# A change to a kernel

A Trainium2 kernel in Tile for eight cores. Each change is traced through the code before it is run; then its result is given, and at the end why.

## The inputs

The reference program's inputs, by name, type and shape, before any split over the cores:

~~~text
x: bfloat16 [8, 512, 32, 32]
L0_conv_gn_w: bfloat16 [512]
L0_conv_gn_b: bfloat16 [512]
L0_conv_qkv_w: bfloat16 [1536, 512]
L0_conv_qkv_b: bfloat16 [1536]
L0_conv_proj_w: bfloat16 [512, 512]
L0_conv_proj_b: bfloat16 [512]
L1_conv_gn_w: bfloat16 [512]
L1_conv_gn_b: bfloat16 [512]
L1_conv_wq: bfloat16 [512, 512]
L1_conv_bq: bfloat16 [512]
L1_conv_wk: bfloat16 [512, 512]
L1_conv_bk: bfloat16 [512]
L1_conv_wv: bfloat16 [512, 512]
L1_conv_bv: bfloat16 [512]
L1_conv_wp: bfloat16 [512, 512]
L1_conv_bp: bfloat16 [512]
~~~

## The kernel

This version passes the check below. Parts that the changes do not touch are left out, as marked.

~~~python
import contextlib
import ml_dtypes
import numpy as np
from concourse import mybir
import concourse.bass as bass
from concourse.replica_groups import get_cc_xor_peer_info
from concourse.kernels.custom_comms.mesh import tile_mesh_allgather_device
F32 = mybir.dt.float32
BF16 = mybir.dt.bfloat16
I32 = mybir.dt.int32
I16 = mybir.dt.int16
ALU = mybir.AluOpType
ACTF = mybir.ActivationFunctionType
AX = mybir.AxisListType
EN = mybir.EngineType
G8 = [list(range(8))]
MAGIC = 12582912.0
EPS = 1e-5
R_LO, R_HI = 1e-30, 1e20
BLK = 256
NB = 4
BLOCKS = [256] * 4
SENDS = [(b, (c, c + 1)) for b in range(3) for c in (0, 2)] + [(3, (c,)) for c in range(4)]
UNITS = [(j, n0) for j in range(4) for n0 in range(0, 1024, 256)]
STEPS = [(u, s2) for u in UNITS for s2 in range(4)]
def input_shard_spec():
    c8 = ("core_a", "core_b", "hbm")
    return {
        "x": (c8, None, None, None),
        "L1_conv_wk": (None, c8),
        "L1_conv_wp": (c8, None),
    }
class Consts:
    pass
def setup_consts(tc, pool):
    nc = tc.nc
    K = Consts()
    idn = np.eye(128, dtype=np.float32)
    grp = np.kron(np.eye(8, dtype=np.float32), np.ones((16, 16), dtype=np.float32)) / 16.0
    K.tab = pool.tile([128, 256], F32, name="ctab")
# ... lines 41 to 44 left out
    K.idb = pool.tile([128, 128], BF16, name="idb")
# ... lines 46 to 51 left out
    K.tab2 = pool.tile([128, 134], F32, name="ctab2")
# ... lines 53 to 56 left out
    K.onesb = pool.tile([128, 128], BF16, name="onesb")
    K.onesf = pool.tile([128, 128], F32, name="onesf")
    K.e0 = pool.tile([128, 128], BF16, name="e0")
    K.grph = pool.tile([128, 128], F32, name="grph")
    nc.gpsimd.tensor_scalar(K.grph[:], K.grp, 0.5, None, op0=ALU.mult)
    return K
def fill_consts(tc, K):
    nc = tc.nc
    nc.gpsimd.dma_start(out=K.tab2[:], in_=K.tab2_src[:, :])
    nc.gpsimd.memset(K.onesb[:], 1.0)
    nc.gpsimd.memset(K.onesf[:], 1.0)
    nc.gpsimd.memset(K.e0[:], 0.0)
    nc.gpsimd.memset(K.e0[0:1, :], 1.0)
def gather_stats(tc, sp, st, n, tag):
    allst = sp.tile([128, 8, 2 * n], F32, name=f"allst{tag}")
    tile_mesh_allgather_device(tc, allst[:], st[:], "R p f -> S p R f", replica_groups=G8)
    return allst
def quant_params(tc, K, sp, ps, allst, n, tag):
    nc = tc.nc
    w = 2 * n
    red = sp.tile([128, w], F32, name=f"red{tag}")
    nc.vector.tensor_reduce(red[:], allst[:].rearrange("p r f -> p f r"), axis=AX.X, op=ALU.max)
    pt = ps.tile([128, 512], F32, name="pt", tag="ps")
    nc.tensor.transpose(pt[0:w, 0:128], red[:], K.idf)
    gm = sp.tile([w, 1], F32, name=f"gm{tag}")
    nc.vector.tensor_reduce(gm[:], pt[0:w, 0:128], axis=AX.X, op=ALU.max)
    yield
    pb = ps.tile([128, 512], F32, name="pb", tag="ps")
# ... lines 85 to 89 left out
    scale = sp.tile([128, n], F32, name=f"scale{tag}")
    inv = sp.tile([128, n], F32, name=f"inv{tag}")
    hi = sp.tile([128, n], F32, name=f"hi{tag}")
# ... lines 93 to 95 left out
    zr = sp.tile([128, n], F32, name=f"zr{tag}")
    lo = sp.tile([128, n], F32, name=f"lo{tag}")
# ... lines 98 to 102 left out
def group_affine_fast(tc, K, sp, pg, stats, avg, w, b, tag):
# ... lines 104 to 114 left out
    mean = sp.tile([128, 4], F32, name=f"mean{tag}")
    m2 = sp.tile([128, 4], F32, name=f"m2{tag}")
    var = sp.tile([128, 4], F32, name=f"var{tag}")
    mw = sp.tile([128, 4], F32, name=f"mw{tag}")
    rstd = sp.tile([128, 4], F32, name=f"rstd{tag}")
    sc = sp.tile([128, 4], F32, name=f"gsc{tag}")
    bi = sp.tile([128, 4], F32, name=f"gbi{tag}")
# ... lines 122 to 131 left out
def global_minmax(tc, K, sp, ps, st, n, tag):
    nc = tc.nc
    w = 2 * n
    allst = sp.tile([128, 8, w], F32, name=f"allst{tag}")
    tile_mesh_allgather_device(tc, allst[:], st[:], "R p f -> S p R f", replica_groups=G8)
    red = sp.tile([128, w], F32, name=f"red{tag}")
    nc.vector.tensor_reduce(red[:], allst[:].rearrange("p r f -> p f r"), axis=AX.X, op=ALU.max)
    pt = ps.tile([128, 512], F32, name="pt", tag="ps")
    nc.tensor.transpose(pt[0:w, 0:128], red[:], K.idf)
    gm = sp.tile([w, 1], F32, name=f"gm{tag}")
    nc.vector.tensor_reduce(gm[:], pt[0:w, 0:128], axis=AX.X, op=ALU.max)
    dg = sp.tile([w, w], F32, name=f"dg{tag}")
    nc.vector.tensor_scalar(dg[:], K.idf[0:w, 0:w], gm[:, 0:1], 0.0, op0=ALU.mult, op1=ALU.max)
    pb = ps.tile([128, 512], F32, name="pb", tag="ps")
    nc.tensor.matmul(pb[:, 0:w], lhsT=K.onesf[0:w, :], rhs=dg[:], start=True, stop=True)
    mm = sp.tile([128, w], F32, name=f"mm{tag}")
    nc.vector.tensor_copy(mm[:], pb[:, 0:w])
    scale = sp.tile([128, n], F32, name=f"scale{tag}")
    inv = sp.tile([128, n], F32, name=f"inv{tag}")
    hi = sp.tile([128, n], F32, name=f"hi{tag}")
# ... lines 152 to 154 left out
    zr = sp.tile([128, n], F32, name=f"zr{tag}")
# ... lines 156 to 159 left out
def group_affine(tc, K, sp, ps, mv, w, b, tag):
    nc = tc.nc
    pg = ps.tile([128, 512], F32, name="pg", tag="ps")
    nc.tensor.matmul(pg[:, 0:8], lhsT=K.grp, rhs=mv[:].rearrange("p t s -> p (t s)"), start=True, stop=True)
    gs = sp.tile([128, 4, 2], F32, name=f"gs{tag}")
    nc.vector.tensor_copy(gs[:], pg[:, 0:8].rearrange("p (t s) -> p t s", s=2))
    var = sp.tile([128, 4], F32, name=f"var{tag}")
# ... lines 167 to 169 left out
    rstd = sp.tile([128, 4], F32, name=f"rstd{tag}")
    nc.scalar.activation(rstd[:], var[:], ACTF.Exp, scale=-0.5)
    sc = sp.tile([128, 4], F32, name=f"gsc{tag}")
    bi = sp.tile([128, 4], F32, name=f"gbi{tag}")
# ... lines 174 to 177 left out
def body_safe(tc, ins, outs, K):
    safe = True
    nc = tc.nc
    PX = "s" if safe else "f"
    out = outs[0]
    PSUM = bass.MemoryType.PSUM
    big = tc.tile_pool(name=PX + "persist", bufs=1)
    with big as pp, tc.tile_pool(name=PX + "psc", bufs=2, space=PSUM) as psc, tc.tile_pool(
        name=PX + "ps", bufs=4, space=PSUM
    ) as ps:
        x1 = [pp.tile([128, 1024], F32, name=f"x1_{t}") for t in range(4)]
        fold = pp.tile([128, 8, 8, 64], BF16, name="fold")
        cols = pp.tile([128, 44], F32, name="cols")
        sm = pp
        st2 = pp.tile([128, 4, 2, 2], F32, name="st2")
        rall = pp.tile([128, 64], F32, name="rall")
        with tc.tile_pool(name=PX + "p1", bufs=1) as p1:
            xt = [p1.tile([128, 1024], BF16, name=f"xt{t}") for t in range(4)]
# ... lines 196 to 198 left out
            wn = [p1.tile([128, 4, 512], BF16, name=f"wn{i}") for i in range(3)]
# ... lines 200 to 204 left out
            vec = p1.tile([40, 128], BF16, name="vec")
# ... lines 206 to 223 left out
            vbc = p1.tile([128, 512], BF16, name="vbc")
# ... lines 225 to 228 left out
            pwn = p1.tile([128, 4, 512], BF16, name="pwn")
            nc.sync.dma_start(out=pwn[:], in_=ins["L0_conv_proj_w"].rearrange("(t p) c -> p t c", p=128))
            w1q = p1.tile([128, 4, 512], BF16, name="w1q")
            nc.sync.dma_start(out=w1q[:], in_=ins["L1_conv_wq"].rearrange("(t p) c -> p t c", p=128))
            w1v = p1.tile([128, 4, 512], BF16, name="w1v")
            nc.sync.dma_start(out=w1v[:], in_=ins["L1_conv_wv"].rearrange("(t p) c -> p t c", p=128))
            w1k = p1.tile([128, 4, 64], BF16, name="w1k")
            nc.sync.dma_start(out=w1k[:], in_=ins["L1_conv_wk"].rearrange("(t p) c -> p t c", p=128))
            w1p = p1.tile([64, 512], BF16, name="w1p")
            nc.sync.dma_start(out=w1p[:], in_=ins["L1_conv_wp"][:, :])
            pv = ps.tile([128, 512], BF16, name="pv", tag="ps")
# ... lines 240 to 242 left out
            bvec = p1.tile([128, 8], BF16, name="bvec")
            nc.scalar.copy(bvec[:], pv[:, 28:36])
            mv = sm.tile([128, 4, 2], F32, name="mv")
            for t in range(4):
                bs = p1.tile([128, 2, 6], F32, name=f"bs{t}")
# ... lines 248 to 250 left out
            m2 = sm.tile([128, 4], F32, name="m2")
# ... lines 252 to 254 left out
            h = [p1.tile([128, 1024], BF16, name=f"h{t}") for t in range(4)]
# ... lines 256 to 262 left out
            wT = [p1.tile([128, 4, 512], BF16, name=f"wT{i}") for i in range(3)]
            pT = p1.tile([128, 4, 512], BF16, name="pT")
            def transpose_w(dst, src, k, eng):
                pw = ps.tile([128, 512], BF16, name="pw", tag="ps")
                for j in range(4):
                    nc.tensor.transpose(pw[:, j * 128 : (j + 1) * 128], src[:, j, k * 128 : (k + 1) * 128], K.idb[:])
                if eng == "act":
                    nc.scalar.copy(dst[:, k, :], pw[:])
                else:
                    nc.vector.tensor_copy(dst[:, k, :], pw[:])
# ... lines 273 to 275 left out
            raw = [[p1.tile([128, 1024], BF16, name=f"raw{i}_{j}") for j in range(4)] for i in range(2)]
            st = sm.tile([128, 4], F32, name="stqk")
            for i in range(2):
                mx = p1.tile([128, 1024], BF16, name=f"mx{i}")
                mn = p1.tile([128, 1024], BF16, name=f"mn{i}")
                cb = (cqb, ckb)[i]
                for j in range(4):
                    pq = psc.tile([128, 1024], F32, name="pq", tag="sc")
# ... lines 284 to 306 left out
            escale = sm.tile([128, 1], F32, name="escale")
# ... lines 308 to 312 left out
            vraw = p1.tile([128, 8, 512], BF16, name="vraw")
            vmx = p1.tile([128, 512], BF16, name="vmx")
            vmn = p1.tile([128, 512], BF16, name="vmn")
            for s in range(8):
                pvv = ps.tile([128, 512], F32, name="pvv", tag="ps")
# ... lines 318 to 326 left out
            stv = sm.tile([128, 2], F32, name="stv")
# ... lines 328 to 330 left out
            q = [p1.tile([128, 1024], BF16, name=f"q{j}") for j in range(4)]
            kp = [p1.tile([128, 1024], BF16, name=f"kp{hd}") for hd in range(8)]
# ... lines 333 to 335 left out
            with tc.tile_pool(name=PX + "y", bufs=2) as yp:
                for j in range(4):
                    for i in (1, 0):
                        y = yp.tile([128, 1024], F32, name="y", tag="y")
# ... lines 340 to 346 left out
                va = p1.tile([128, 8, 8, 65], BF16, name="va")
                nc.gpsimd.memset(va[:, :, :, 64:65], 1.0)
                for s2 in range(4):
                    y = yp.tile([128, 1024], F32, name="y", tag="y")
# ... lines 351 to 363 left out
                w1pT = p1.tile([128, 4, 64], BF16, name="w1pT")
                pp_ = ps.tile([128, 512], BF16, name="pp_", tag="ps")
# ... lines 366 to 368 left out
                fmine = p1.tile([128, 8, 64], BF16, name="fmine")
                fbm = p1.tile([1, 2, 64], BF16, name="fbm")
                pf = ps.tile([128, 512], F32, name="pf", tag="ps")
                for kind in range(2):
                    L, R = ((w1q, w1k), (w1v, w1pT))[kind]
# ... lines 374 to 383 left out
                pf2 = ps.tile([128, 512], F32, name="pf2", tag="ps")
                for kind in range(2):
                    R = (w1k, w1pT)[kind]
# ... lines 387 to 398 left out
                fbp = p1.tile([128, 2, 64], BF16, name="fbp")
                fbg = p1.tile([128, 2, 8, 64], BF16, name="fbg")
# ... lines 401 to 405 left out
                pc = ps.tile([128, 512], F32, name="pc", tag="ps")
# ... lines 407 to 415 left out
                fcol = pp.tile([128, 8], F32, name="fcol")
                nc.vector.tensor_copy(fcol[:], pc[:, 0:8])
                nc.vector.tensor_tensor(fcol[:, 4:8], fcol[:, 4:8], cbp, op=ALU.add)
            with tc.tile_pool(name=PX + "att", bufs=2) as ap:
                PT = {}
                av = {}
                def scores_fast(u, s):
                    j, n = divmod(u, 2)
                    if s == 0:
                        PT[u] = ap.tile([128, 8, 2, 512], BF16, name="PT", tag="PT")
                    pq = psc.tile([128, 2, 512], F32, name="pq", tag="sc")
# ... lines 427 to 435 left out
                def scores_safe(u, c):
                    j, n = divmod(u, 2)
                    if c == 0:
                        PT[u] = ap.tile([128, 8, 2, 512], BF16, name="PT", tag="PT")
                    h2, tt = divmod(c, 4)
                    t = n * 4 + tt
                    pq = psc.tile([128, 1024], F32, name="pq", tag="sc")
# ... lines 443 to 451 left out
                def softmax_rows_T(pq, scale_ap, imm, dst):
                    rm = ap.tile([128, 1], F32, name="rm", tag="rm")
# ... lines 454 to 458 left out
                    pr = ap.tile([128, 1024], BF16, name="pr", tag="pr")
                    nc.scalar.activation(pr[:], pq[:], ACTF.Exp, bias=rm[:, 0:1], scale=scale_ap if imm is None else imm)
                    pt = ps.tile([128, 8, 128], BF16, name="ptr", tag="ps")
# ... lines 462 to 464 left out
                def av_chunk(u, c):
# ... lines 466 to 468 left out
                    if tt == 0:
                        av[u, h2] = ps.tile([128, 4, 65], F32, name="av", tag="ps")
                    a = av[u, h2]
                    for s in range(8):
# ... lines 473 to 478 left out
                        )
                asb = {}
                def av_norm(u, h2):
                    if h2 == 0:
                        asb[u] = ap.tile([128, 4, 2, 64], BF16, name="asb", tag="asb")
                    a = av[u, h2]
                    rr = rall[:, (u * 2 + h2) * 4 : (u * 2 + h2) * 4 + 4]
                    nc.vector.reciprocal(rr, a[:, :, 64])
                    nc.vector.tensor_tensor(asb[u][:, :, h2, :], a[:, :, 0:64], rr.unsqueeze(2).broadcast_to([128, 4, 64]), op=ALU.mult)
                def proj_unit(u):
                    j, n = divmod(u, 2)
                    pt = ps.tile([128, 512], BF16, name="pta", tag="ps")
                    for tt in range(4):
                        nc.tensor.transpose(pt[:, tt * 128 : (tt + 1) * 128], asb[u][:, tt].rearrange("p h c -> p (h c)"), K.idb[:])
                    aT = ap.tile([128, 512], BF16, name="aT", tag="aT")
                    nc.vector.tensor_scalar(aT[:], pt[:], sv[:, 0:1], None, op0=ALU.mult)
                    for o in range(4):
                        pj = ps.tile([128, 512], F32, name="pj", tag="ps")
                        nc.tensor.matmul(pj[:], lhsT=pT[:, j, o * 128 : (o + 1) * 128], rhs=aT[:], start=True, stop=True)
                        xs = x1[o][:, n * 512 : (n + 1) * 512]
                        if j < 3:
                            nc.vector.tensor_tensor(xs, pj[:], xs, op=ALU.add)
                        else:
                            nc.vector.scalar_tensor_tensor(xs, pj[:], 1.0, xs, op0=ALU.mult, op1=ALU.add, accum_out=st2[:, o, n, 0:1])
                            junk = ap.tile([128, 512], BF16, name="junk", tag="junk")
# ... lines 504 to 508 left out
                for u in range(9):
                    for c in range(8):
                        if u < 8:
                            sc_fn(u, c)
                        if u > 0:
                            av_chunk(u - 1, c)
                            if c in (3, 7):
                                av_norm(u - 1, c // 4)
                        if u > 1 and c == 1:
                            proj_unit(u - 2)
                proj_unit(7)
        mv1 = sm.tile([128, 4, 2], F32, name="mv1")
# ... lines 521 to 523 left out
        with tc.tile_pool(name=PX + "l1", bufs=1) as lp, tc.tile_pool(name=PX + "l1b", bufs=2) as lb:
            recv = [lp.tile([128, 8, 4, BLK], BF16, name=f"recv{b}") for b in range(NB)]
            h1 = [lp.tile([128, 1024], BF16, name=f"h1_{t}") for t in range(4)]
# ... lines 527 to 533 left out
            g = [lp.tile([128, 1024], BF16, name=f"g{t}") for t in range(4)]
            for i in range(4):
                pq = psc.tile([128, 1024], F32, name="pq", tag="sc")
# ... lines 537 to 549 left out
            vp = lp.tile([128, 8, 512], BF16, name="vp")
            for m in range(8):
                pvv = ps.tile([128, 512], F32, name="pvv", tag="ps")
# ... lines 553 to 567 left out
            fl = lp.tile([128, 2 * NB + 2], F32, name="fl")
            def l1_scores(b):
                P1[b] = lb.tile([128, 8, BLK], BF16, name="P1", tag="P1")
                n0 = b * BLK
                if not safe:
                    for mq in range(2):
                        pq = psc.tile([128, 4, BLK], F32, name="pq", tag="sc")
# ... lines 575 to 585 left out
                else:
                    for nt in range(BLK // 128):
                        nn = n0 + nt * 128
                        pq = psc.tile([128, 1024], F32, name="pq", tag="sc")
# ... lines 590 to 598 left out
                        rm = lb.tile([128, 1], F32, name="rm", tag="rm")
                        nc.vector.tensor_reduce(rm[:], pq[:], axis=AX.X, op=ALU.max)
                        nc.vector.tensor_scalar(rm[:], rm[:], -SC1, None, op0=ALU.mult)
                        pr = lb.tile([128, 1024], BF16, name="pr", tag="pr")
                        nc.scalar.activation(pr[:], pq[:], ACTF.Exp, bias=rm[:, 0:1], scale=SC1)
                        pt = ps.tile([128, 8, 128], BF16, name="ptr", tag="ps")
# ... lines 605 to 607 left out
                f4 = lb.tile([128, 4, BLK], BF16, name="f4", tag="f4")
# ... lines 609 to 611 left out
                rinv[b] = (lb.tile([128, BLK], F32, name="rinv", tag="rinv"), f4)
            def l1_out(b):
                n0 = b * BLK
                ri, f4 = rinv[b]
                pz = ps.tile([128, 512], F32, name="pz", tag="ps")
                nc.tensor.matmul(pz[:, 0:BLK], lhsT=K.onesb[:], rhs=f4[:, 0], start=True, stop=True)
                nc.vector.reciprocal(ri[:], pz[:, 0:BLK])
                ot = lb.tile([128, 4, BLK], BF16, name="ot", tag="ot")
                for cc2 in range(2):
                    po = ps.tile([128, 2, BLK], F32, name="po", tag="ps")
# ... lines 622 to 627 left out
                    tmp = lb.tile([128, 2, BLK], F32, name="tmp", tag="tmp")
# ... lines 629 to 644 left out
def body_fast(tc, ins, outs, K):
    nc = tc.nc
    out = outs[0]
    PSUM = bass.MemoryType.PSUM
    with tc.manual_schedule(engines={EN.PE, EN.Activation, EN.DVE}), tc.tile_pool(name="persist", bufs=1) as pp, tc.tile_pool(
        name="psc", bufs=2, space=PSUM
    ) as psc:
        x1 = [pp.tile([128, 1024], F32, name=f"x1_{t}") for t in range(4)]
        fold = pp.tile([128, 8, 8, 64], BF16, name="fold")
        colsG = pp.tile([128, 8], F32, name="colsG")
        colsA = pp.tile([128, 8], F32, name="colsA")
        colsB = pp.tile([128, 24], F32, name="colsB")
        fcol = pp.tile([128, 8], F32, name="fcol")
        st2 = pp.tile([128, 4, 4, 2], F32, name="st2")
        rall = pp.tile([128, 64], F32, name="rall")
# ... lines 660 to 663 left out
        warm = pp.tile([128, 512], BF16, name="warm")
        nc.vector.memset(warm[:], 0.0)
        def warm_pe(n):
            pw = psc.tile([128, 1024], F32, name="pwarm", tag="sc")
            for _ in range(n):
                nc.tensor.matmul(pw[:, 0:512], lhsT=warm[:, 0:128], rhs=warm[:], start=True, stop=True)
        with tc.tile_pool(name="p1", bufs=1) as p1, tc.tile_pool(name="ring", bufs=17) as rp, contextlib.ExitStack() as stack:
            raw = [[p1.tile([128, 1024], BF16, name=f"raw{i}_{j}") for j in range(4)] for i in range(2)]
            vraw = p1.tile([128, 8, 512], BF16, name="vraw")
            q = [p1.tile([128, 1024], BF16, name=f"q{j}") for j in range(4)]
            kp = [p1.tile([128, 1024], BF16, name=f"kp{hd}") for hd in range(4)]
            va = p1.tile([128, 8, 8, 65], BF16, name="va")
            pT = p1.tile([128, 4, 512], BF16, name="pT")
            fmine = p1.tile([128, 8, 64], BF16, name="fmine")
            fbp = p1.tile([128, 2, 64], BF16, name="fbp")
            fbg = p1.tile([128, 2, 8, 64], BF16, name="fbg")
            def quant1(y, src, inv, eng="dve"):
                if eng == "act":
                    nc.scalar.activation(y, src, ACTF.Copy, scale=inv)
                else:
                    nc.vector.tensor_scalar(y, src, inv, None, op0=ALU.mult)
            def quant2(dst, y, lo, hi):
                nc.vector.tensor_scalar(dst, y, hi, lo, op0=ALU.min, op1=ALU.max)
            p0 = stack.enter_context(tc.tile_pool(name="p0", bufs=1))
            ap = stack.enter_context(tc.tile_pool(name="att", bufs=2))
            with tc.tile_pool(name="ps", bufs=4, space=PSUM) as ps:
                xt = [p0.tile([128, 1024], BF16, name=f"xt{t}") for t in range(4)]
# ... lines 691 to 693 left out
                wn = [p0.tile([128, 4, 512], BF16, name=f"wn{i}") for i in range(3)]
                wv_ = ins["L0_conv_qkv_w"].rearrange("(j h t c) k -> t h c j k", h=2, t=3, c=64)
                vecG = p0.tile([8, 128], BF16, name="vecG")
                vecA = p0.tile([8, 128], BF16, name="vecA")
                vecB = p0.tile([24, 128], BF16, name="vecB")
                qb = ins["L0_conv_qkv_b"].rearrange("(j h t c) -> t j h c", h=2, t=3, c=64)
                def load_rows(dst, i, r):
                    d = dst[i * 4 : i * 4 + 4, :]
                    if len(r.shape) == 3:
                        d = d.rearrange("p (h c) -> p h c", h=2)
                    nc.gpsimd.dma_start(out=d, in_=r)
                def row4(name):
                    return ins[name].rearrange("(a b) -> a b", b=128)
# ... lines 707 to 714 left out
                vbc = p0.tile([128, 512], BF16, name="vbc")
# ... lines 716 to 723 left out
                w1q = p0.tile([128, 4, 512], BF16, name="w1q")
                nc.sync.dma_start(out=w1q[:], in_=ins["L1_conv_wq"].rearrange("(t p) c -> p t c", p=128))
                w1k = p0.tile([128, 4, 64], BF16, name="w1k")
                nc.sync.dma_start(out=w1k[:], in_=ins["L1_conv_wk"].rearrange("(t p) c -> p t c", p=128))
                w1p = p0.tile([64, 512], BF16, name="w1p")
                nc.sync.dma_start(out=w1p[:], in_=ins["L1_conv_wp"][:, :])
                w1v = p0.tile([128, 4, 512], BF16, name="w1v")
                nc.sync.dma_start(out=w1v[:], in_=ins["L1_conv_wv"].rearrange("(t p) c -> p t c", p=128))
                pwn = p0.tile([128, 4, 512], BF16, name="pwn")
# ... lines 733 to 735 left out
                wT = [p0.tile([128, 4, 512], BF16, name=f"wT{i}") for i in range(3)]
                def transpose_w_pe(src, k):
                    pw = ps.tile([128, 512], BF16, name="pw", tag="ps")
                    for j in range(4):
                        nc.tensor.transpose(pw[:, j * 128 : (j + 1) * 128], src[:, j, k * 128 : (k + 1) * 128], K.idb[:])
                    return pw
                def transpose_w(dst, src, k):
                    pw = transpose_w_pe(src, k)
                    nc.scalar.copy(dst[:, k, :], pw[:])
                def transpose_vec(vec, n):
                    pv = ps.tile([128, 512], BF16, name="pv", tag="ps")
                    nc.tensor.transpose(pv[:, 0:n], vec[:], K.idb[0:n, 0:n])
                    return pv
                mv = pp.tile([128, 4, 2], F32, name="mv")
                junk = p0.tile([128, 1024], BF16, name="junk0")
                mvh = pp.tile([128, 2], F32, name="mvh")
                for t in (0, 2, 3):
                    bs = p0.tile([128, 2, 6], F32, name=f"bs{t}")
# ... lines 754 to 766 left out
                pg = ps.tile([128, 512], F32, name="pg", tag="ps")
# ... lines 768 to 793 left out
                h = [p0.tile([128, 1024], BF16, name=f"h{t}") for t in range(4)]
# ... lines 795 to 798 left out
                stp = pp.tile([128, 4, 4], F32, name="stp")
                nc.vector.memset(stp[:, 1:4:2, 3:4], 0.0)
                def minmax_tree(mx, mn, w, cx, cn):
                    while w > 256:
                        w //= 2
                        nc.vector.tensor_tensor(mx[:, 0:w], mx[:, 0:w], mx[:, w : 2 * w], op=ALU.max)
                        nc.vector.tensor_tensor(mn[:, 0:w], mn[:, 0:w], mn[:, w : 2 * w], op=ALU.min)
                    nc.vector.tensor_reduce(cx, mx[:, 0:w], axis=AX.X, op=ALU.max)
                    nc.vector.tensor_reduce(cn, mn[:, 0:w], axis=AX.X, op=ALU.min, negate=True)
                def project_qk(i, between):
                    mx = p0.tile([128, 1024], BF16, name="mx", tag="mx")
                    mn = p0.tile([128, 1024], BF16, name="mn", tag="mn")
                    cb = (cqb, ckb)[i]
                    for j in range(4):
                        r = raw[i][j]
                        if i == 0 and j == 3:
                            for n in range(2):
                                sl = slice(n * 512, n * 512 + 512)
                                ph = ps.tile([128, 512], F32, name="ph", tag="ps")
# ... lines 818 to 827 left out
                        pq = psc.tile([128, 1024], F32, name="pq", tag="sc")
# ... lines 829 to 845 left out
                vmx = p0.tile([128, 1024], BF16, name="vmx")
                vmn = p0.tile([128, 1024], BF16, name="vmn")
                vv = vraw[:].rearrange("p (a b) c -> p a (b c)", b=2)
                def q_transposes(j):
                    for k in ((0, 1), (2,), (3,), ())[j]:
                        transpose_w(wT[0], wn[0], k)
# ... lines 852 to 854 left out
                bvec = p0.tile([128, 8], BF16, name="bvec")
# ... lines 856 to 858 left out
                def v_transposes(j):
                    transpose_w(wT[2], wn[2], j)
                    if j == 2:
                        transpose_w(wT[2], wn[2], 3)
                project_qk(0, v_transposes)
                stqk = pp.tile([128, 4], F32, name="stqk")
                nc.vector.tensor_reduce(stqk[:], stp[:], axis=AX.X, op=ALU.max)
                allqk = gather_stats(tc, pp, stqk, 2, "qk")
                w1pT = p0.tile([128, 4, 64], BF16, name="w1pT")
                def v_mm(s, ks):
                    pq, sl = vps[s]
                    for k in ks:
                        nc.tensor.matmul(pq[:, sl], lhsT=h[k][:, s * 128 : (s + 1) * 128], rhs=wT[2][:, k, :], start=k == 0, stop=False)
                def v_bias(s):
                    pq, sl = vps[s]
                    nc.tensor.matmul(pq[:, sl], lhsT=K.e0[:], rhs=vbc[:], start=False, stop=True)
                vps = {}
                def v_alloc(s2):
                    pq = psc.tile([128, 1024], F32, name="pq", tag="sc")
                    for b in range(2):
                        vps[2 * s2 + b] = (pq, slice(b * 512, b * 512 + 512))
                    return pq
# ... lines 881 to 885 left out
                pp_ = ps.tile([128, 512], BF16, name="pp_", tag="ps")
# ... lines 887 to 900 left out
                def quant_ops(j):
                    def y(i):
                        ya[i, j] = p1.tile([128, 1024], I16, name=f"y{i}", tag=f"y{i}")
                        quant1(ya[i, j][:], raw[i][j][:], iqk[:, i : i + 1])
                    def k2(c0=0, c1=1024):
                        quant2(kp[j][:, c0:c1], ya[1, j][:, c0:c1], lqk[:, 1:2], hqk[:, 1:2])
                    def q2(c0=0, c1=1024):
                        quant2(q[j][:, c0:c1], ya[0, j][:, c0:c1], lqk[:, 0:1], hqk[:, 0:1])
                    return y, k2, q2
# ... lines 910 to 915 left out
                escale = pp.tile([128, 1], F32, name="escale")
                nc.vector.scalar_tensor_tensor(escale[:], sqk[:, 0:1], 0.125, sqk[:, 1:2], op0=ALU.mult, op1=ALU.mult)
                PT = {}
                def scores(i):
                    (j, n0), s2 = STEPS[i]
                    pq = psc.tile([128, 2, 2, 256], F32, name="pq", tag="sc")
# ... lines 922 to 932 left out
                    PT[i] = rp.tile([128, 2, 2, 256], BF16, name="PT", tag="PT")
# ... lines 934 to 942 left out
                vmx2 = p0.tile([128, 512], BF16, name="vmx2")
                vmn2 = p0.tile([128, 512], BF16, name="vmn2")
# ... lines 945 to 949 left out
                for b in range(2):
                    ph = ps.tile([128, 512], F32, name="ph", tag="ps")
# ... lines 952 to 962 left out
                vmx, vmn = vmx2, vmn2
                stv = pp.tile([128, 2], F32, name="stv")
                minmax_tree(vmx, vmn, 512, stv[:, 0:1], stv[:, 1:2])
                allv = gather_stats(tc, pp, stv, 1, "v")
            with tc.tile_pool(name="pav", bufs=2, space=PSUM) as pav, tc.tile_pool(name="pm", bufs=2, space=PSUM) as pm:
                av = {}
                asb = {}
                aT = {}
                def av_step(i):
                    (j, n0), s2 = STEPS[i]
                    u = i // 4
                    if s2 == 0:
                        av[u] = pav.tile([128, 512], F32, name="av", tag="av")[:, 0:260].rearrange("p (m c) -> p m c", c=65)
                    for b in range(2):
                        for h2 in range(2):
                            for tt in range(2):
                                nc.tensor.matmul(
                                    av[u][:, tt * 2 + h2, :],
                                    lhsT=PT[i][:, h2, b, tt * 128 : (tt + 1) * 128],
                                    rhs=va[:, 2 * s2 + b, 2 * j + h2, :],
                                    start=s2 == 0 and b == 0 and tt == 0 and h2 == 0,
                                    stop=s2 == 3 and b == 1,
                                    skip_group_check=True,
                                )
                    if s2 == 3:
                        asb[u] = ap.tile([128, 4, 64], BF16, name="asb", tag="asb")
                        r0 = j * 16 + n0 // 64
                        rr = rall[:, r0 : r0 + 4]
                        a = av[u]
                        nc.vector.reciprocal(rr, a[:, :, 64])
                        nc.vector.tensor_tensor(asb[u][:], a[:, :, 0:64], rr.unsqueeze(2).broadcast_to([128, 4, 64]), op=ALU.mult)
                def proj_t(u):
                    pt = (pav.tile([128, 512], BF16, name="pta", tag="av") if u == 15 else pm.tile([128, 512], BF16, name="pta", tag="pm"))
                    for tt in range(2):
                        nc.tensor.transpose(
                            pt[:, tt * 128 : (tt + 1) * 128], asb[u][:, 2 * tt : 2 * tt + 2].rearrange("p h c -> p (h c)"), K.idb[:]
                        )
                    aT[u] = ap.tile([128, 256], BF16, name="aT", tag="aT", bufs=3)
                    if u == 15:
                        nc.scalar.activation(aT[u][:], pt[:, 0:256], ACTF.Copy, scale=sv[:, 0:1])
                    else:
                        nc.vector.tensor_scalar(aT[u][:], pt[:, 0:256], sv[:, 0:1], None, op0=ALU.mult)
                def proj_o(u, o):
                    j, n0 = UNITS[u]
                    pj = pm.tile([128, 512], F32, name="pj", tag="pm")
                    nc.tensor.matmul(pj[:, 0:256], lhsT=pT[:, j, o * 128 : (o + 1) * 128], rhs=aT[u][:], start=True, stop=True)
                    xs = x1[o][:, n0 : n0 + 256]
                    if j < 3:
                        nc.vector.tensor_tensor(xs, pj[:, 0:256], xs, op=ALU.add)
                    else:
                        nc.vector.scalar_tensor_tensor(xs, pj[:, 0:256], 1.0, xs, op0=ALU.mult, op1=ALU.add, accum_out=st2[:, u - 12, o, 0:1])
                def squares(u, o, eng):
                    j, n0 = UNITS[u]
                    jk = ap.tile([128, 256], BF16, name="junk", tag=f"junk{eng}")
                    xs = x1[o][:, n0 : n0 + 256]
                    if eng == "act":
                        nc.scalar.activation(jk[:], xs, ACTF.Square, accum_out=st2[:, u - 12, o, 1:2])
                    else:
                        nc.vector.scalar_tensor_tensor(jk[:], xs, 1.0, xs, op0=ALU.mult, op1=ALU.mult, accum_out=st2[:, u - 12, o, 1:2])
                def v_quant():
                    yv = {}
                    def first(s2):
                        yv[s2] = ap.tile([128, 1024], I16, name="yv", tag="yv")
                        quant1(yv[s2][:], vv[:, s2], iv[:, 0:1])
                    def second(s2):
                        quant2(
                            va[:, 2 * s2 : 2 * s2 + 2, :, 0:64].rearrange("p a h c -> p (a h) c"),
                            yv[s2][:].rearrange("p (g c) -> p g c", c=64),
                            lv[:, 0:1],
                            hv[:, 0:1],
                        )
                    return first, second
                pfs = {}
                def fold_part(kind, c):
                    L, R = ((w1q, w1k), (w1v, w1pT))[kind]
                    if c == 0 and kind == 0:
                        pfs[0] = pm.tile([128, 512], F32, name="pf", tag="pm")
# ... lines 1040 to 1048 left out
                def fold_bias():
                    pf2 = pm.tile([128, 512], F32, name="pf2", tag="pm")
                    for kind in range(2):
                        R = (w1k, w1pT)[kind]
# ... lines 1053 to 1061 left out
                def fold_send(pf2):
                    nc.vector.tensor_copy(fmine[:].rearrange("p a b -> p (a b)"), pfs[0][:])
                    nc.vector.tensor_copy(fbp[0:1].rearrange("p a b -> p (a b)"), pf2[0:1, 0:128])
                    tile_mesh_allgather_device(tc, fold[:], fmine[:], "R p k f -> S p k R f", replica_groups=G8)
                    tile_mesh_allgather_device(tc, fbg[:], fbp[:], "R p k f -> S p k R f", replica_groups=G8)
                def fold_cols():
                    pc = pm.tile([128, 512], F32, name="pc", tag="pm")
# ... lines 1069 to 1079 left out
                class TagPool:
                    def tile(self, *a, **k):
                        k["tag"] = "av"
                        return pav.tile(*a, **k)
                def proj_w_transpose(k):
                    pw = pm.tile([128, 512], BF16, name="pw", tag="pm")
                    for j in range(4):
                        nc.tensor.transpose(pw[:, j * 128 : (j + 1) * 128], pwn[:, j, k * 128 : (k + 1) * 128], K.idb[:])
                    return lambda: nc.vector.tensor_copy(pT[:, k, :], pw[:])
                qv = quant_params(tc, K, pp, TagPool(), allv, 1, "v")
                N = len(STEPS)
                LAG = 16
                QV0 = 5
                AV0 = 7
                nav = 0
                pend = []
                sq = []
                turn = []
                def one_av(i):
                    nonlocal nav
                    av_step(nav)
                    nav += 1
                    if nav % 4 == 0:
                        turn.append((i + (1 if nav > 4 else 3), nav // 4 - 1))
                def piece_t(i):
                    _, u = turn.pop(0)
                    proj_t(u)
                    pend.extend((i + 2, u, k) for k in range(4))
                def piece_o(i):
                    _, u, o = pend.pop(0)
                    proj_o(u, o)
                    if u >= 12:
                        sq.append((i + 2, u, o))
                def burst(i, room):
                    go = True
                    while go:
                        go = False
                        if room > 0.13 and (turn and turn[0][0] <= i or pend and pend[0][0] <= i):
                            if turn and turn[0][0] <= i:
                                piece_t(i)
                            else:
                                piece_o(i)
                            room -= 0.131
                            go = True
                        if room > 0.26 and nav < min(N, i - 1, i - AV0 if i < AV0 + 4 else N):
                            one_av(i)
                            room -= 0.267
                            go = True
                for i in range(N):
                    while nav <= i - LAG:
                        one_av(i)
                    if i > 2:
                        scores(i)
                    if i == 3:
                        for c in range(8):
                            fold_part(c // 4, c % 4)
                    if i == 4:
                        fold_send(fold_bias())
                    if i == QV0:
                        next(qv)
                    if i == QV0 + 1:
                        sv, iv = next(qv)
                        pcopies = [proj_w_transpose(0)]
                        vq1, vq2 = v_quant()
                        vq1(0)
                        lv, hv = next(qv)
                        for s2 in range(4):
                            vq2(s2)
                            if s2 < 3:
# ... lines 1149 to 1160 left out
                    if 7 <= i <= 8:
                        dummy = pav.tile([128, 512], F32, name="dummy", tag="av")
                        nc.tensor.matmul(dummy[:], lhsT=warm[:, 0:128], rhs=warm[:], start=True, stop=True)
                    if i % 2 == 1:
                        burst(i, 1.1 if i < 16 else 0.65 if i in (17, 19) else 0.95 if i < N - 12 else 0.95)
                        if i == 13:
                            pcopies[1]()
                    if sq and sq[0][0] <= i < N - 1 and sq[0][1] == 12:
                        squares(*sq.pop(0)[1:], "dve")
                        if sq and sq[0][0] <= i and sq[0][1] == 12:
                            squares(*sq.pop(0)[1:], "dve")
                for i in range(N, N + N - nav):
                    one_av(i)
                    if turn and turn[0][0] < i:
                        piece_t(N)
                    elif pend:
                        piece_o(N)
                for k in range(2):
                    if pend:
                        piece_o(N)
                early = [p[1:] for p in sq]
                for u, o in early[:8]:
                    squares(u, o, "act")
                late = early[8:]
                while turn:
                    piece_t(N)
                rest = [p[1:] for p in pend]
                pg = pav.tile([128, 512], F32, name="pg", tag="av")
                ga = group_affine_fast(
# ... lines 1190 to 1196 left out
                for u, o in late[1:] + rest:
                    squares(u, o, "dve" if u == 15 and o == 3 else "act")
                next(ga)
                next(ga)
                warm_pe(7)
                gsc1, gbi1 = next(ga)
        with tc.tile_pool(name="l1", bufs=1) as lp, tc.tile_pool(name="l1b", bufs=2) as lb, tc.tile_pool(
            name="ps1", bufs=4, space=PSUM
        ) as ps:
            NB = len(BLOCKS)
            starts = [sum(BLOCKS[:b]) for b in range(NB)]
            recv = [lp.tile([128, 8, len(cts), BLOCKS[b]], BF16, name=f"recv{i}") for i, (b, cts) in enumerate(SENDS)]
            h1 = [lp.tile([128, 1024], BF16, name=f"h1_{t}") for t in range(4)]
            for n in range(2):
                sl = slice(n * 512, n * 512 + 512)
                for t in range(4):
                    if t == 3 or (n == 1 and t == 2):
                        nc.scalar.activation(h1[t][:, sl], x1[t][:, sl], ACTF.Identity, bias=gbi1[:, t : t + 1], scale=gsc1[:, t : t + 1])
                    else:
# ... lines 1216 to 1218 left out
            g = [lp.tile([128, 1024], BF16, name=f"g{t}") for t in range(4)]
            for i0 in (0, 2):
                pgq = {i: psc.tile([128, 1024], F32, name="pq", tag="sc") for i in (i0, i0 + 1)}
# ... lines 1222 to 1236 left out
            vp = lp.tile([128, 8, 512], BF16, name="vp")
            def l1_v(m):
                pvv = ps.tile([128, 512], F32, name="pvv", tag="ps")
# ... lines 1240 to 1254 left out
            fl = lp.tile([128, 2 * NB], F32, name="fl")
            MB = max(BLOCKS)
            def l1_scores(b, sums=True):
                w = BLOCKS[b]
                n0 = starts[b]
                P1[b] = lb.tile([128, 8, MB], BF16, name="P1", tag="P1")
                per = min(1024 // w, 8)
                for mq in range(8 // per):
                    pq = psc.tile([128, 1024], F32, name="pq", tag="sc")
# ... lines 1264 to 1277 left out
                f4 = lb.tile([128, 4, MB], BF16, name="f4", tag="f4")
# ... lines 1279 to 1282 left out
            def l1_norm(b):
                w = BLOCKS[b]
                pz = ps.tile([128, 512], F32, name="pz", tag="ps")
                nc.tensor.matmul(pz[:, 0:w], lhsT=K.onesb[:], rhs=F4[b][:, 0, 0:w], start=True, stop=True)
                ri = lb.tile([128, MB], F32, name="rinv", tag="rinv")
                nc.scalar.activation(ri[:, 0:w], pz[:, 0:w], ACTF.Ln)
                nc.scalar.activation(ri[:, 0:w], ri[:, 0:w], ACTF.Exp, scale=-1.0)
                RI[b] = ri
            RI = {}
            PO = {}
            def l1_mm(b, cc2):
                w = BLOCKS[b]
                po = PO[b, cc2] = ps.tile([128, 2, 256], F32, name="po", tag="ps")
                for c, ct in enumerate(cc2):
                    for m in range(8):
                        nc.tensor.matmul(
                            po[:, c, 0:w], lhsT=vp[:, m, ct * 128 : (ct + 1) * 128], rhs=P1[b][:, m, 0:w], start=m == 0, stop=m == 7
                        )
            def l1_evac(b, cc2):
                w = BLOCKS[b]
                n0 = starts[b]
                nn = len(cc2)
                po = PO[b, cc2]
                ri = RI[b]
                ot = lb.tile([128, nn, w], BF16, name="ot", tag=f"ot{nn}", bufs=3)
                tmp = lb.tile([128, 2, MB], F32, name="tmp", tag="tmp")
                nc.vector.tensor_tensor(tmp[:, 0:nn, 0:w], po[:, 0:nn, 0:w], ri[:, 0:w].unsqueeze(1).broadcast_to([128, nn, w]), op=ALU.mult)
                for c, ct in enumerate(cc2):
                    nc.vector.tensor_tensor(ot[:, c, :], tmp[:, c, 0:w], x1[ct][:, n0 : n0 + w], op=ALU.add)
                return ot
            orr = out.rearrange("b c h w -> b c (h w)").rearrange("b (t p) n -> p b t n", p=128)
            gall = lp.tile([128, 8, 1], F32, name="gall")
            with tc.collective(replica_groups=G8, shared_outs=[r[:] for r in recv] + [gall[:]], sems=len(SENDS) + 1) as cc:
# ... lines 1316 to 1342 left out
                def out_part(i):
                    b, cts = SENDS[i]
                    l1_mm(b, cts)
                    if b not in RI:
                        l1_norm(b)
                    send(i, l1_evac(b, cts))
                def window(b):
                    w = BLOCKS[b]
                    nc.vector.tensor_reduce(fl[:, 2 * b : 2 * b + 1], RI[b][:, 0:w], axis=AX.X, op=ALU.max)
                    nc.vector.tensor_reduce(fl[:, 2 * b + 1 : 2 * b + 2], RI[b][:, 0:w], axis=AX.X, op=ALU.min)
# ... lines 1353 to 1371 left out
                mm_ = lp.tile([128, 4], F32, name="mm_")
# ... lines 1373 to 1375 left out
                good = lp.tile([128, 1], F32, name="good")
                nc.vector.scalar_tensor_tensor(good[:], mm_[:, 1:2], R_LO, mm_[:, 0:1], op0=ALU.is_ge, op1=ALU.mult)
                P = P1[3]
                w = BLOCKS[3]
                f2 = lb.tile([128, 2, MB], BF16, name="f2", tag="f4")
                nc.vector.tensor_tensor(f2[:], P[:, 0:2], P[:, 2:4], op=ALU.add)
                nc.vector.tensor_tensor(f2[:, 0], f2[:, 0], f2[:, 1], op=ALU.add)
                def last_mm(ct, ms):
                    for m in ms:
                        nc.tensor.matmul(
                            PO[3, (ct,)][:, 0, 0:w],
                            lhsT=vp[:, m, ct * 128 : (ct + 1) * 128],
                            rhs=P[:, m, 0:w],
                            start=m == 0,
                            stop=m == 7,
                        )
                for ct in range(4):
                    PO[3, (ct,)] = ps.tile([128, 2, 256], F32, name="po", tag="ps")
                    last_mm(ct, range(4))
                pz = psc.tile([128, 1024], F32, name="pz", tag="sc")
# ... lines 1396 to 1400 left out
                RI[3] = lb.tile([128, MB], F32, name="rinv", tag="rinv")
# ... lines 1402 to 1413 left out
            pfl = ps.tile([128, 512], F32, name="pfl", tag="ps")
            nc.tensor.matmul(pfl[0:1, 0:8], lhsT=K.onesf[:, 0:1], rhs=gall[:].rearrange("p r f -> p (r f)"), start=True, stop=True)
            fsum = lp.tile([1, 1], F32, name="fsum")
            nc.vector.tensor_reduce(fsum[:], pfl[0:1, 0:8], axis=AX.X, op=ALU.add)
            flag = pp.tile([1, 1], I32, name="flag")
# ... lines 1419 to 1421 left out
def kernel(tc, ins, outs):
    with tc.tile_pool(name="consts", bufs=1) as cp:
        K = setup_consts(tc, cp)
        bad = body_fast(tc, ins, outs, K)
        with tc.If(bad == 1, preferred_fallthrough_block=False):
            body_safe(tc, ins, outs, K)
~~~

## The check

Each version is built for the chip and then run in the instruction-level simulator with its race detector on. The run must end, and the outputs must be finite and agree with the reference within bounds. A version can fail by a data race, a semaphore race, a deadlock, NaN or inf, wrong values, a read of memory that it has not written, or a refusal by the build. The simulator fills memory that was never written with NaN and refuses most reads of bytes that still belong to an earlier tile. Tile gives a tile its slot at its first write; tiles of one tag take their slots in the order in which the code first writes them, while other ready work may be reordered; a deadlock over slots is found when the kernel is built. The race detector takes semaphore waits and drains, with what follows from them, as order. Queue order serves between TensorE's matmuls and transposes, except in the row-tile case below; on another engine it does not order a compute instruction's write after an earlier compute instruction's read, whatever the distance. It also counts as data races, when nothing orders them, two engines on one PSUM bank and 32-partition quadrant, reads included; two matmuls from different row tiles of one tiling mode into one bank and quadrant; and two Pool instructions in which different Q7 cores both read or both write the same 16 partitions, the cores being counted from each operand's start partition. A wait on an engine's compute instruction covers its earlier compute instructions. Most reads of SBUF or PSUM bytes last written under another tensor's name are refused, padding included.

## Change 1, to the kernel above

~~~diff
--- before.py
+++ after.py
@@ -1112,14 +1112,18 @@
                         sq.append((i + 2, u, o))
                 def burst(i, room):
                     go = True
+                    most = 9
+                    if 19 < i and turn and turn[0][0] <= i:
+                        most, room = 2, 1.07
                     while go:
                         go = False
-                        if room > 0.13 and (turn and turn[0][0] <= i or pend and pend[0][0] <= i):
+                        if room > 0.13 and most > 0 and (turn and turn[0][0] <= i or pend and pend[0][0] <= i):
                             if turn and turn[0][0] <= i:
                                 piece_t(i)
                             else:
                                 piece_o(i)
                             room -= 0.131
+                            most -= 1
                             go = True
                         if room > 0.26 and nav < min(N, i - 1, i - AV0 if i < AV0 + 4 else N):
                             one_av(i)
~~~

### Trace

1. The diff, in order.
 - `most = 9`: a per-burst cap on projection pieces.
 - `if 19 < i and turn and turn[0][0] <= i: most, room = 2, 1.07`: in an odd step after 19 with a ready transpose, two pieces and a larger budget.
 - `most > 0` and `most -= 1`: apply the cap.
 No operand or tile changes. What `burst` itself moves is the emission order of `one_av`, `proj_t` and `proj_o`, hence, among others, the slot turnover of `asb` (2), `aT` (3), `pm` (2), `av` (2) and the ring (17).

2. Ring: does a score ever wait for an unemitted AV step? `while nav <= i - LAG: one_av(i)` stands before `scores(i)`, so nav is at least i-15 there and PT[i-17] has its reader emitted. The bound `i - 1` keeps AV behind scores. Closed.

3. First trips, where the new branch is idle.
 - i=9: the bound is 2, so nav=2.
 - i=11: four AV steps, nav=6, turn (14,0).
 - i=13: nav=10, turn (14,1).
 - i=15: T(0), av, T(1), av, av; nav=13, turn (16,2).
 - i=17, room 0.65: T(2), av, O(0,0); nav=14.
 - i=19: O(0,1), av, O(0,2); nav=15.
 - i=21, no ready turn, room 0.95: O(0,3), av (nav=16, turn (22,3)), O(1,0), av, O(1,1); nav=17.
 Pending: O(1,2), O(1,3), O(2,0..3).

4. New branch at i=23. Budget: 1.07 to 0.939 (T(3)), 0.672 (av), 0.541 (O(1,2)), cap reached, 0.274 (av), 0.007 (av). nav=20, turn (24,4). aT[3] takes aT[0]'s slot, whose last reader O(0,3) came at 21. Pending: O(1,3), O(2,0..3), O(3,0..3).

5. i=25: the ready turn goes first, so T(4), av, O(1,3), av, av; nav=23. aT[4] needs aT[1]'s slot, yet O(1,3) comes after T(4) in the code. Is that already a cycle? `nc.vector.tensor_scalar(aT[u][:], pt[:, 0:256], ...)` waits on VectorE, while TensorE goes on to O(1,3). Its `pj` takes the `pm` slot of O(1,2), whose VectorE add precedes the aT[4] write. O(1,3) can run and frees aT[1]. No cycle here.

6. i=27, no ready turn: O(2,0), av (nav=24, turn (28,5)), O(2,1), av, O(2,2); nav=25. i=29: T(5), av, O(2,3), av, av; nav=28, which the bound 28 allows, and turn (30,6). aT[5] needs aT[2], whose last reader O(2,3) is the next projection: the same escape as step 5. Pending: O(3,0..3), O(4,0..3), O(5,0..3).

7. i=31: turn (30,6) is ready. Order: T(6), av, O(3,0), av; the bound 30 then stops AV. aT[6] must take the slot of aT[3], since aT[4] and aT[5] hold the other two and are unread. aT[3]'s readers are O(3,0..3), all emitted after T(6). `pm` holds two tiles:
 - pta(6), written by T(6), read only by the aT[6] write;
 - pj(3,0), written by O(3,0), read by its VectorE add, which the code places after the aT[6] write.
 O(3,1) needs a third `pm` tile. Its slot must come from pta(6), the older one, or from pj(3,0). The first is released by the aT[6] write, which waits for O(3,3). The second is released by an add behind that blocked write on VectorE.

8. Could VectorE run the add early? `tc.manual_schedule(engines={EN.PE, EN.Activation, EN.DVE})` names TensorE and VectorE for this body, so code order holds on both, and the Trainium skill's PSUM page calls the VectorE queue strict FIFO. Thus O(3,1) waits for VectorE, VectorE for O(3,3), and O(3,3) follows O(3,1) on TensorE. The cycle closes.

9. Did the old pacing reach this? With room 0.95 each burst issued up to three pieces and two AV steps, so six pieces per four AV steps against the five needed, and the backlog shrank. The new branch issues two pieces with up to three AV steps, so the backlog grows to twelve before T(6).

10. Remaining places. `asb` is safe up to here: asb[6] is not yet written, and asb[5] follows T(3). The left-out lines around `vq2` and in `scores` are not guessed at; the printed pacing alone sets the order of steps 3 to 7. No new operand, unwritten read or semaphore appears.

11. Ranking: the only fault found is the slot cycle among aT[6], `pm` and O(3,1..3), fixed by code order rather than timing. The forecast is a deadlock found when the kernel is built.

Verdict before the run: it deadlocks (chance of passing: 5 in 100).

### Result

The version deadlocked.

~~~text
concourse.bass_interp.DeadlockException: Deadlock detected!
Tile aT_1309 (needed by I-1310, InstTensorScalarPtr from kernel.py::1004) is waiting for a slot of tag 'aT' (without tag= or offset=, a tile's tag is its name) of pool 'att' (bufs=3); all of that tag's slots are held by aT_1114, aT_1167, aT_1260.
Tile pj_1345 (needed by I-1346, InstMatmult from kernel.py::1008) is waiting for a slot of tag 'pm' of pool 'pm' (bufs=2); all of that tag's slots are held by pj_1320, pta_1306.
If the tiles on a line above must be live at the same time, raise bufs= for their tag or give some of them another tag.
Core 0, ins I-1322, InstTensorTensor from kernel.py::1011 deadlocked waiting for instruction I-1310, InstTensorScalarPtr from kernel.py::1004 to start in instruction I-1322
Core 0, ins I-1347, InstTensorTensor from kernel.py::1011 deadlocked waiting for instruction I-1346, InstMatmult from kernel.py::1008 to complete in instruction I-1347
Core 0, ins I-1347, InstTensorTensor from kernel.py::1011 deadlocked waiting for instruction I-1322, InstTensorTensor from kernel.py::1011 to start in instruction I-1347
Core 0, ins I-1348, InstMatmult from kernel.py::979 deadlocked waiting for instruction I-1346, InstMatmult from kernel.py::1008 to start in instruction I-1348
Core 0, ins I-1349, InstMatmult from kernel.py::979 deadlocked waiting for instruction I-1348, InstMatmult from kernel.py::979 to start in instruction I-1349
Core 0, ins I-1350, InstMatmult from kernel.py::979 deadlocked waiting for instruction I-1349, InstMatmult from kernel.py::979 to start in instruction I-1350
Core 0, ins I-1351, InstMatmult from kernel.py::979 deadlocked waiting for instruction I-1
~~~

## Trying a fix

Step 7 found this cycle: `aT_1309` is the tile of T(6), held up by three `aT` tiles; `pj_1345` is O(3,1), held up by `pj_1320` and `pta_1306` in `pm`; I-1322 is the add of O(3,0) behind I-1310. A transpose needs at most eight projections pending, and the tail must absorb the backlog that the capped bursts leave.

~~~diff
--- before.py
+++ after.py
@@ -1114,10 +1114,10 @@
                     go = True
                     most = 9
-                    if 19 < i and turn and turn[0][0] <= i:
+                    if 19 < i and turn and turn[0][0] <= i and len(pend) < 9:
                         most, room = 2, 1.07
                     while go:
                         go = False
                         if room > 0.13 and most > 0 and (turn and turn[0][0] <= i or pend and pend[0][0] <= i):
-                            if turn and turn[0][0] <= i:
+                            if turn and turn[0][0] <= i and len(pend) < 9:
                                 piece_t(i)
                             else:
@@ -1180,7 +1180,6 @@
                     elif pend:
                         piece_o(N)
-                for k in range(2):
-                    if pend:
-                        piece_o(N)
+                while len(pend) > 2:
+                    piece_o(N)
                 early = [p[1:] for p in sq]
                 for u, o in early[:8]:
~~~

With at most eight projections pending, T(u) finds every reader of aT[u-3] already emitted. Recounted, T(6) moves to step 33 and T(14) to step 64, and each asb[u] still follows T(u-2). The tail drains to O(14,2) and O(14,3), which leaves ten squares and two late ones, as before the change. No tile grows. The risk left is the unprinted lines near the tail, likely tuned to that state, and the larger AV lead; it weighs little. Chance of passing: 84 in 100.

The patched version passed the check.

The patched version passed, though it was not run on a chip. It cures the cycle but adds a little more order than the run demanded: "A transpose needs at most eight projections pending" is too strong, since T(4) got through with nine. It gives up the capped burst at step 25 and moves T(7) from step 35 to 37. The tail loop rests on a guess at left-out lines, and no run tested it alone.

## Why change 1 failed

A tile waits for a slot of its tag, and an engine in manual order does not step over a waiting instruction, as the code and the message show. So the readers of the slot being reused must be emitted first, or stay able to run. Before the change, the room of 0.95 gave up to three pieces per two AV steps: O(1,3) came at i=23, ahead of T(4) at i=27, and later transposes met a smaller backlog.

On a chip. The build stops while the instructions are being ordered, so no program exists and nothing reaches a chip.

The trace in hindsight. The forecast of the trace was right, by the true cause; steps 7 and 8 decided it. The recount of steps 3 to 6 agrees (nav 17 after i=21, then 20, 23, 25 and 28).

One clause of step 10 is false: "asb[6] is not yet written". AV step 27 has `s2 == 3` and u=6, and is emitted at i=29; T(6) at i=31 reads that tile. `asb` is safe to this point because asb[6] takes asb[4]'s slot, already read by T(4) at i=25.

The failing run settles that the code order holds on VectorE here. The patched version keeps the order of T(6) behind O(3,3) by the count of pending projections, and passes with the same tiles. The trace rested on no left-out line.

To carry over. When a change re-paces producers and consumers under a manual schedule, replay the bursts and check that the last reader of the slot being reused is emitted before its next writer, or that the other pools leave a way for that reader to run.
